# A change to a kernel

A Trainium2 kernel in Tile. Each change is traced through the code before it is run; then its result is given, and at the end why.

## The inputs

The reference program's inputs, by name, type and shape:

~~~text
x: float32 [4, 512, 512]
ctx_2048: float32 [4, 512, 512]
g_xattn: float32 [2]
g_ffn: float32 [2]
L0_xattn_w: float32 [512]
L0_xattn_u: float32 [512]
L0_ffn_w1: float32 [2048, 512]
L0_ffn_w2: float32 [2048, 512]
L0_ffn_w3: float32 [512, 2048]
L1_xattn_wq: float32 [512, 512]
L1_xattn_bq: float32 [512]
L1_xattn_wkv: float32 [1024, 512]
L1_xattn_bkv: float32 [1024]
L1_xattn_wp: float32 [512, 512]
L1_xattn_bp: float32 [512]
L1_ffn_gamma: float32 [512]
L1_ffn_W: float32 [512, 512]
~~~

## The kernel

This version passes the check below. Parts that the changes do not touch are left out, as marked.

~~~python
import math
from itertools import groupby
from contextlib import ExitStack
import concourse.bass as bass
import concourse.tile as tile
from concourse import mybir
from concourse.masks import make_identity
from concourse._compat import with_exitstack
F32 = mybir.dt.float32
F32R = mybir.dt.float32r
BF16 = mybir.dt.bfloat16
I8 = mybir.dt.int8
I32 = mybir.dt.int32
AF = mybir.ActivationFunctionType
ALU = mybir.AluOpType
AX = mybir.AxisListType
PSUM = bass.MemoryType.PSUM
DRAM = bass.MemoryType.DRAM
P = 128
MAGIC = 12582912.0
LN_EPS = 1e-5
RMS_EPS = 1e-6
NEG_INF = -1e38
# ... lines 24 to 45 left out
):
    nc = tc.nc
    NB, T, D = x.shape
    FF = w1.shape[0]
    NT, NC, NF = T // P, D // P, FF // D
    NH, DH = 16, 32
    NP = NH // 2
    QSCALE = 1.0 / math.sqrt(DH)
    GS = 64
    ROWS = 3
    NG = D // GS
    cp = ctx.enter_context(tc.tile_pool(name="const", bufs=1))
    st = ctx.enter_context(tc.tile_pool(name="state", bufs=4))
    sm = ctx.enter_context(tc.tile_pool(name="small", bufs=4))
    ring = ctx.enter_context(tc.tile_pool(name="ring", bufs=5))
    ff = ctx.enter_context(tc.tile_pool(name="ffn", bufs=2))
    wk = ctx.enter_context(tc.tile_pool(name="wkv", bufs=1))
    psum = {}
    dr = ctx.enter_context(tc.tile_pool(name="scratch", bufs=1, space=DRAM))
    ident = cp.tile([P, P], F32, name="ident")
    make_identity(nc, ident)
    identb = cp.tile([P, P], BF16, name="identb")
    nc.vector.tensor_copy(identb, ident)
    ones = cp.tile([P, P], F32, name="ones")
    nc.gpsimd.memset(ones, 1.0)
    comb = cp.tile([P, 2, DH], F32, name="comb")
# ... lines 72 to 78 left out
    magic = cp.tile([P, 2], F32, name="magic")
    nc.gpsimd.memset(magic[:, 0:1], MAGIC)
    nc.gpsimd.memset(magic[:, 1:2], -MAGIC)
    wqT = cp.tile([P, NC, D], BF16, name="wqT")
    wpT = cp.tile([P, NC, D], BF16, name="wpT")
    wfT = cp.tile([P, NC, D], BF16, name="wfT")
    gates = cp.tile([P, 4], F32, name="gates")
    wc = cp.tile([P, NC], F32, name="wc")
    uc = cp.tile([P, NC], F32, name="uc")
    wcn = cp.tile([P, NC], F32, name="wcn")
    ucn = cp.tile([P, NC], F32, name="ucn")
    bqc = cp.tile([P, NC], F32, name="bqc")
    bp_b = cp.tile([P, D], F32, name="bp_b")
    gamma_b = cp.tile([P, D], F32, name="gamma_b")
    sq = cp.tile([P, NC], F32, name="sq")
    swp_b = cp.tile([P, D], F32, name="swp_b")
    coef = cp.tile([P, 4], F32, name="coef")
    wD = [[dr.tile([P, NC, D], F32, name=f"wD{m}_{f}") for f in range(NF)] for m in range(3)]
    cD = [dr.tile([P, NC, T], F32, name=f"cD{b}") for b in range(NB)]
    kD = [[dr.tile([2, P, T], F32, name=f"kD{b}_{g}") for g in range(NC)] for b in range(NB)]
    vD = [dr.tile([P, NT, D], F32, name=f"vD{b}") for b in range(NB)]
    qD = [[dr.tile([2, P, T], F32, name=f"qD{b}_{g}") for g in range(NC)] for b in range(NB)]
    def psum_tile(name, tag, dtype=F32):
        pool, bufs = psum["now"]
        return pool.tile([P, D], dtype, name=name, tag=tag, bufs=bufs[tag])
    def bank(name, dtype=F32):
        return psum_tile(name, "m", dtype)
    def behind(ins, other):
        tc.add_manual_dep(
            ins.ins,
            other.ins.name,
            mybir.DependencyInfo(
                mybir.DependencyClass.NoSync, mybir.DependencyReason.DATA
            ),
        )
    turn = {"on": True}
    def in_turn(ins):
        if "on" in turn:
            if "ahead" in turn:
                behind(ins, turn["ahead"])
            turn["last"] = ins
        return ins
    def next_turn():
        if "last" in turn:
            turn["ahead"] = turn["last"]
    def matmul(*args, **kwargs):
        return in_turn(nc.tensor.matmul(*args, **kwargs))
    def transpose(*args):
        return in_turn(nc.tensor.transpose(*args))
    def blocks(a):
        return a.rearrange("p (c q) -> p c q", q=P)
    def bcast(row):
        return row.unsqueeze(0).to_broadcast([P, row.shape[0]])
    def columns(row):
        return row.rearrange("(c p) -> p c", p=P)
    def rsqrt(v, n):
        half = sm.tile([P, n], I32, name="rs_half", tag="rs_half")
        nc.vector.tensor_scalar(half, v.bitcast(I32), 1, None, ALU.logical_shift_right)
        y = sm.tile([P, n], F32, name="rs_y", tag="rs_y")
# ... lines 138 to 140 left out
        for _ in range(3):
            t = sm.tile([P, n], F32, name="rs_t", tag="rs_t")
            nc.vector.scalar_tensor_tensor(t, y, -0.5, v, ALU.mult, ALU.mult)
            nc.vector.tensor_tensor(t, t, y, ALU.mult)
            y2 = sm.tile([P, n], F32, name="rs_y", tag="rs_y")
# ... lines 146 to 148 left out
    def rsqrt_aside(v, n):
        half = sm.tile([P, n], I32, name="rs_half", tag="rs_half")
        nc.vector.tensor_scalar(half, v.bitcast(I32), 1, None, ALU.logical_shift_right)
        y = sm.tile([P, n], F32, name="rs_y", tag="rs_y")
# ... lines 153 to 155 left out
        for _ in range(3):
            t = sm.tile([P, n], F32, name="rs_t", tag="rs_t")
# ... lines 158 to 160 left out
            y2 = sm.tile([P, n], F32, name="rs_y", tag="rs_y")
# ... lines 162 to 164 left out
    def layernorm(xb, rms=False, tiles=range(NT), pinned=False):
        n = len(tiles)
        mv = sm.tile([P, n, 2], F32, name="mv", tag="mv")
        for i, t in enumerate(tiles):
            s6 = sm.tile([P, 6], F32, name="s6", tag="s6")
# ... lines 170 to 173 left out
        v = sm.tile([P, n], F32, name="ln_v", tag="ln_v")
# ... lines 175 to 180 left out
        r = sm.tile([P, 2, n], F32, name="ln_r", tag="ln_r", bufs=6)
# ... lines 182 to 184 left out
    def centred(dst, xb, r, t):
        nc.scalar.activation(dst, xb[:, t, :], AF.Identity, bias=r[t][1], scale=r[t][0])
    def centred_aside(dst, xb, r, t):
        nc.gpsimd.tensor_scalar(dst, xb[:, t, :], r[t][0], r[t][1], ALU.mult, ALU.add)
    def absmax(dst, src):
        nc.vector.tensor_reduce(dst, src, AX.X, ALU.max, apply_absolute_value=True)
    def quantise(dst, src, rscale, lo, hi=127.0):
        nc.vector.tensor_scalar(src, src, rscale, hi, ALU.mult, ALU.min)
        nc.vector.tensor_scalar(src, src, lo, MAGIC, ALU.max, ALU.add)
        nc.vector.tensor_scalar(dst, src, MAGIC, None, ALU.subtract)
    def int8_scale(s, r, amax):
        nc.vector.tensor_scalar(s, amax, 1.0 / 127.0, 1e-8, ALU.mult, ALU.max)
        nc.vector.reciprocal(r, s)
    def rounded(src, r):
        nc.scalar.activation(src, src, AF.Identity, bias=magic[:, 0:1], scale=r)
    def transposed_rows(dst, src):
        pt = bank("qr_ps")
        for c in range(NC):
            transpose(pt[:, c * P : (c + 1) * P], src[:, c * P : (c + 1) * P], ident)
        nc.scalar.activation(dst, blocks(pt), AF.Identity, bias=magic[:, 1:2])
    def in_steps(chains, delay):
        ahead = []
        for j, chain in enumerate(chains):
            lag = delay * j if isinstance(delay, int) else delay[j]
            ahead += [(k + lag, -j, chain) for k in range(10)]
        for _, group in groupby(sorted(ahead, key=lambda a: a[:2]), key=lambda a: a[0]):
            went = False
            for _, _, chain in group:
                went = next(chain, None) is not None or went
                next_turn()
            if went:
                yield
    def split(half, src, bias):
        nc.scalar.activation(half[:, 0, :], src, AF.Identity, bias=bias)
        nc.vector.scalar_tensor_tensor(
            half[:, 1, :], src, bias, half[:, 0, :].bitcast(F32), ALU.add, ALU.subtract
        )
    def vectors():
        for i, g in enumerate((g_xattn, g_ffn)):
            nc.sync.dma_start(out=gates[:, 2 * i : 2 * i + 2], in_=bcast(g))
        nc.scalar.activation(gates, gates, AF.Tanh)
        with nc.allow_non_contiguous_dma(reason="a few short vectors, once"):
            nc.sync.dma_start(out=wc, in_=columns(wkv_w))
            nc.sync.dma_start(out=uc, in_=columns(wkv_u))
            nc.sync.dma_start(out=bqc, in_=columns(bq))
        nc.vector.tensor_scalar(bqc, bqc, QSCALE, None, ALU.mult)
        nc.vector.tensor_scalar(wcn, wc, -1.0, None, ALU.mult)
        nc.vector.tensor_scalar(ucn, uc, -1.0, None, ALU.mult)
    class Weights:
        def __init__(self, pool):
            self.pool = pool
            self.raw, self.sign, self.wT, self.ints = {}, {}, {}, {}
            self.asum = cp.tile([P, 3, NF, NC], F32, name="asum")
            self.sp = cp.tile([P, NC], F32, name="sp")
        def load(self, key, src):
            wn = self.pool.tile([P, NC, D], F32, name="wn", tag="wn", bufs=2)
            nc.sync.dma_start(out=wn, in_=src.rearrange("(j p) c -> p j c", p=P))
            self.raw[key] = wn
# ... lines 243 to 255 left out
        def fetch(self, m, f):
            cut = slice(f * D, (f + 1) * D)
            self.load((m, f), (w1[cut, :], w2[cut, :], w3[:, cut])[m])
        def magnitudes(self, m, f, after=None):
            wn = self.raw.pop((m, f))
            for j in range(NC):
                ins = nc.scalar.activation(
                    wn[:, j, :],
                    wn[:, j, :],
                    AF.Abs,
                    accum_out=self.asum[:, m, f, j : j + 1],
                )
                if after is not None:
                    behind(ins, after)
        def signs(self, m, f, sums=True):
            sg = self.pool.tile([P, NC, D], BF16, name="sg", tag="sg", bufs=2)
            ins = nc.scalar.activation(sg, self.raw[m, f], AF.Sign)
            if f == 0 and m < 2:
                behind(ins, exps[NC - 1])
            self.sign[m, f] = sg
            if sums:
                self.magnitudes(m, f, ins)
            else:
                del self.raw[m, f]
        def turned(self, m, f):
            wT = ring.tile([P, NC, D], F32R, name="wT", tag="w")
            yield from self.transposed(
                self.sign.pop((m, f)), lambda c: wT[:, c, :], m + f if f else None
            )
            nc.sync.dma_start(out=wD[m][f], in_=wT.bitcast(F32))
            self.wT[m, f] = wT
        def mean_abs(self, sums, count):
            tot = bank("tot_ps")[:, 0:1]
            matmul(tot, lhsT=ones, rhs=sums, start=True, stop=True)
            m = sm.tile([P, 1], F32, name="mean", tag="mean")
            nc.vector.tensor_scalar(m, tot, 1.0 / count, None, ALU.mult)
            return m
        def mean(self, m):
            s = sm.tile([P, 1], F32, name="asum1", tag="asum1")
            nc.vector.tensor_reduce(
                s, self.asum[:, m].rearrange("p f j -> p (f j)"), AX.X, ALU.add
            )
            return self.mean_abs(s, FF * D)
        def up_scales(self):
            nc.vector.tensor_scalar(coef[:, 0:1], self.mean(0), 0.5, None, ALU.mult)
            nc.vector.tensor_tensor(coef[:, 1:2], coef[:, 0:1], self.mean(1), ALU.mult)
        def down_scale(self):
            nc.vector.tensor_tensor(coef[:, 2:3], self.mean(2), gates[:, 2:3], ALU.mult)
        def rounded(self, key):
            wn = self.raw.pop(key)
            am = sm.tile([P, NC], F32, name="w_am", tag="w_am")
            absmax(am, wn)
            s = sq if key == "q" else self.sp
            r = sm.tile([P, NC], F32, name="w_r", tag="w_r")
            int8_scale(s, r, am)
            wi = self.pool.tile([P, NC, D], BF16, name="wi", tag="sg", bufs=2)
            for j in range(NC):
                quantise(wi[:, j, :], wn[:, j, :], r[:, j : j + 1], -127.0)
            self.ints[key] = wi
            if key == "q":
                nc.vector.tensor_scalar(sq, sq, QSCALE, None, ALU.mult)
        def ternary_sums(self):
            wn = self.raw["f"]
            part = sm.tile([P, GS], F32, name="w_part", tag="w_part", bufs=1)
            self.fsum = fsum = cp.tile([P, 1], F32, name="fsum")
            pieces = wn.rearrange("p j c -> p (j c)").rearrange("p (a c) -> p a c", a=GS)
            nc.vector.tensor_reduce(part, pieces, AX.X, ALU.add, apply_absolute_value=True)
            nc.vector.tensor_reduce(fsum, part, AX.X, ALU.add)
        def ternary(self):
            wn = self.raw.pop("f")
            mf = self.mean_abs(self.fsum, D * D)
            nc.vector.tensor_scalar(mf, mf, 1e-5, None, ALU.add)
            nc.vector.tensor_scalar(
                coef[:, 3:4], mf, gates[:, 3:4], 1.0 / 127.0, ALU.mult, ALU.mult
            )
            rf = cp.tile([P, 1], F32, name="rf")
            nc.vector.reciprocal(rf, mf)
            wi = self.pool.tile([P, NC, D], BF16, name="wi", tag="sg", bufs=2)
            for j in range(NC):
                quantise(wi[:, j, :], wn[:, j, :], rf, -1.0, 1.0)
            self.ints["f"] = wi
        def ints_turned(self, key):
            dst = {"q": wqT, "p": wpT, "f": wfT}[key]
            yield from self.transposed(self.ints.pop(key), lambda c: dst[:, c, :], 0)
        def output_scales(self):
            pb = bank("pb_ps")
            for j in range(NC):
                full = self.pool.tile([P, P], F32, name="w_full", tag="w_full", bufs=2)
                nc.vector.tensor_copy(full, self.sp[:, j : j + 1].to_broadcast([P, P]))
                transpose(pb[:, j * P : (j + 1) * P], full, ident)
            nc.vector.tensor_scalar(swp_b, pb, gates[:, 1:2], None, ALU.mult)
            nc.sync.dma_start(out=bp_b, in_=bcast(bp))
            nc.vector.tensor_scalar(bp_b, bp_b, gates[:, 1:2], None, ALU.mult)
    class Context:
        def __init__(self, pool):
            self.pool = pool
            self.bkc = pool.tile([P, NC], F32, name="bkc")
            self.bv_b = gamma_b
            self.wkvT = pool.tile([P, NC, 2 * D], F32, name="wkvT")
            self.cT, self.cn, self.raw = {}, {}, []
            self.second = st.tile([P, NC, T], F32, name="cT1", tag="xb")
        def transposed(self, dst, src):
            pt = bank("ct_ps")
            for c in range(NC):
                transpose(pt[:, c * P : (c + 1) * P], src[:, c * P : (c + 1) * P], ident)
            nc.scalar.copy(dst, blocks(pt))
        def fetch(self, b):
            if b < 2:
                cn = [
                    ff.tile([P, 2, D], F32, name="cn", tag=("xp", "hr")[b], bufs=3 - b)
                    for _ in range(2)
                ]
            else:
                whole = self.pool.tile([P, NC, D], F32, name="cn", tag="wn", bufs=2)
                cn = [whole[:, 2 * h : 2 * h + 2, :] for h in range(2)]
            rows = cond[b].rearrange("(j p) c -> p j c", p=P)
            for h in range(2):
                nc.sync.dma_start(out=cn[h], in_=rows[:, 2 * h : 2 * h + 2, :])
            self.cn[b] = cn
        def load(self, b):
            if b == 1:
                cT = self.second
            else:
                cT = self.pool.tile([P, NC, T], F32, name=f"cT{b}", tag="cT")
            self.cT[b] = cT
            for t in range(NT):
                self.transposed(cT[:, :, t * P : (t + 1) * P], self.cn[b][t // 2][:, t % 2, :])
            del self.cn[b]
            if b > 1:
                nc.sync.dma_start(out=cD[b], in_=cT)
        def weights(self, i):
            wn = ring.tile([P, NC, D], F32, name="wkv_n", tag="w")
            half = wkv[i * D : (i + 1) * D, :]
            nc.sync.dma_start(out=wn, in_=half.rearrange("(j p) c -> p j c", p=P))
            self.raw.append(wn)
            if i:
                return
            with nc.allow_non_contiguous_dma(reason="a short vector, once"):
                nc.sync.dma_start(out=self.bkc, in_=columns(bkv[0:D]))
            nc.sync.dma_start(out=self.bv_b, in_=bcast(bkv[D : 2 * D]))
        def weights_turned(self, i):
            wn = self.raw[i]
            for j in range(NC):
                at = i * D + j * P
                self.transposed(self.wkvT[:, :, at : at + P], wn[:, j, :])
        def keys_values(self, b, tag):
            cT = self.cT[b]
            store = lambda: None
            for g in range(NC):
                kp = psum_tile("k_ps", tag)
# ... lines 406 to 413 left out
                half = self.pool.tile([P, 2, T], F32R, name="k_half", tag="k_half", bufs=2)
# ... lines 415 to 420 left out
            for t in range(NT):
# ... lines 422 to 430 left out
                V = self.pool.tile([P, D], F32, name="V", tag="k_half", bufs=2)
# ... lines 432 to 436 left out
    def load_batch(b):
        xb = st.tile([P, NT, D], F32, name=f"xb{b}", tag="xb")
        rows = x[b].rearrange("(t p) d -> p t d", p=P)
        if b:
            nc.sync.dma_start(out=xb, in_=rows)
        else:
            for t in range(NT):
                nc.sync.dma_start(out=xb[:, t, :], in_=rows[:, t, :])
        return xb
    exps = {}
    def wkv_layer(b, xb):
        kT = wk.tile([P, NC, T], F32, name=f"wk_k{b}", tag="wk_k")
# ... lines 449 to 453 left out
        for t in range(NT):
            if b or t == 0:
                xn = wk.tile([P, D], F32, name="wk_xn", tag="wk_v")
            else:
                xn = ff.tile([P, D], F32, name="wk_xn", tag="ff_a", bufs=3)
# ... lines 459 to 464 left out
        def chunk(c):
            def row(name):
                if b == 0 and c % 3:
                    return ff.tile([P, T + 1], F32, name=name, tag=(None, "ff_a", "xp")[c % 3], bufs=3)
                return wk.tile([P, T + 1], F32, name=name, tag=name)
            if b > 1:
                v = wk.tile([P, T], F32, name="wk_v", tag="wk_v")
# ... lines 472 to 479 left out
            if b == 0 and c < 3:
                e = ring.tile([P, 4, T], F32, name="wk_e", tag="w")
            else:
                e = wk.tile([P, 4, T], F32, name="wk_e", tag="wk_e")
# ... lines 484 to 536 left out
    def grouped(a):
        return a.rearrange("p (g c) -> p g c", c=GS)
    def quantised(src):
        s = sm.tile([P, NG], F32, name="qg_s", tag="qg_s")
        absmax(s, grouped(src))
        nc.vector.tensor_scalar(s, s, 1e-5, 1.0 / 127.0, ALU.max, ALU.mult)
        r = sm.tile([P, NG], F32, name="qg_r", tag="qg_r")
        nc.vector.reciprocal(r, s)
        qi = ff.tile([P, D], I8, name="qg_i", tag="qg_i", bufs=1)
# ... lines 546 to 548 left out
        qb = ff.tile([P, D], BF16, name="qg_b", tag="qg_b", bufs=1)
# ... lines 550 to 554 left out
    def parts(src, tag, bufs, pool=None):
        pt = bank("tp_ps")
        for c in range(NC):
            transpose(pt[:, c * P : (c + 1) * P], src[:, c * P : (c + 1) * P], ident)
        part = (pool or ff).tile([P, 2, D], F32R, name=tag, tag=tag, bufs=bufs)
        nc.scalar.copy(part[:, 0, :], pt)
        nc.vector.tensor_tensor(
            part[:, 1, :], pt, part[:, 0, :].bitcast(F32), ALU.subtract
        )
        return part
    def ffn_layer(xb, made=None):
# ... lines 566 to 568 left out
        def inputs(t):
            xn = ff.tile([P, D], F32, name="ff_xn", tag="ff_a", bufs=3)
            centred(xn, xb, r, t)
            hidden[t] = quantised(xn)
        def inputs_parts(t):
            last = t == 3 and made
            xparts[t] = parts(hidden.pop(t), "xp", 1 if last else 3, made.pool if last else None)
        def weights(m, f):
            if made:
                wT[m, f] = made.wT.pop((m, f))
            else:
                wT[m, f] = ring.tile([P, NC, D], F32R, name="wT", tag="w")
                nc.sync.dma_start(out=wT[m, f].bitcast(F32), in_=wD[m][f])
# ... lines 582 to 596 left out
        def gate(hp):
            z = ff.tile([P, D], F32, name="ff_z", tag="ff_a", bufs=3)
            nc.scalar.activation(z, hp, AF.Tanh, scale=coef[:, 0:1])
            nc.vector.scalar_tensor_tensor(z, z, 1.0, hp, ALU.add, ALU.mult)
            return z
        def gated(t, f, z, hp):
            nc.vector.scalar_tensor_tensor(z, hp, coef[:, 1:2], z, ALU.mult, ALU.mult)
            hidden[t, f] = quantised(z)
        def gate_parts(t, f):
            hparts[t, f] = parts(hidden.pop((t, f)), "hr", 2)
        def down(t, f):
# ... lines 608 to 612 left out
            for c in range(NC):
                for n in range(2):
                    matmul(
                        acc[t],
                        lhsT=part[:, n, c * P : (c + 1) * P],
                        rhs=wT[2, f][:, c, :],
                        start=(f == 0 and c == 0 and n == 0),
                        stop=(f == NF - 1 and c == NC - 1 and n == 1),
                    )
            if f == NF - 1:
# ... lines 623 to 625 left out
                )
        units = [
            (size * k + i, f) for k in range(NT // size) for f in range(NF) for i in range(size)
        ]
        for t in range(size):
# ... lines 631 to 633 left out
            yield
        for t in range(0 if size < NT else NT, size):
            inputs_parts(t)
            yield
        if not made:
            weights(0, 0)
            weights(1, 0)
        for n in range(len(units) + 2):
            now = n < len(units)
            if now:
                t, f = units[n]
                i = t % size
                if i == min(1, size - 1) and not made:
                    weights(2, f)
                after = units[n + 1] if n + 1 < len(units) else None
                if after and after[1] != f and not made:
                    weights(0, after[1])
                z = gate(up(t, f, 0))
            yield
            if n > 1:
                down(*units[n - 2])
            yield
            if size == NT and n + 1 < NT:
                inputs_parts(n + 1)
                next_turn()
            if now:
                gated(t, f, z, up(t, f, 1))
            if now and after and after[1] != f and not made:
                weights(1, after[1])
            yield
            if 0 < n <= len(units):
                gate_parts(*units[n - 1])
            if now and size < NT:
                next_turn()
                if (t, f) in ((0, 1), (1, 2)):
                    inputs(f + 1)
                elif (t, f) in ((1, 1), (1, 3)):
                    inputs_parts(2 if f == 1 else 3)
            if n < len(units) + 1:
                yield
    whole = {}
    def attention_layer(b, xb, pool, tiles=range(NT)):
        lo, n = tiles[0] * P, len(tiles) * P
        alone = b == NB - 1
        if b not in whole:
            whole[b] = (
                pool.tile([P, NC, T], BF16, name="at_xqT", tag="at_xqT", bufs=1),
                pool.tile([P, T], F32, name="at_sxb", tag="at_sxb", bufs=1),
                pool.tile([P, NT, D], F32, name="at_o", tag="at_o", bufs=1),
            )
        xqT, sxb, o_all = whole[b]
        def row(name, dtype=F32):
            return pool.tile([P, D], dtype, name=name, tag="at_row", bufs=ROWS)
        def prepared(t, r):
            xn = row("at_xn")
            centred_aside(xn, xb, r, t)
            s = sm.tile([P, 2], F32, name="at_s", tag="at_s")
            yield True
            absmax(s[:, 0:1], xn)
            int8_scale(s[:, 0:1], s[:, 1:2], s[:, 0:1])
            rounded(xn, s[:, 1:2])
            full = row("at_full")[:, 0:P]
            nc.gpsimd.tensor_scalar(full, ones, s[:, 0:1], None, ALU.mult)
            yield True
            transposed_rows(xqT[:, :, t * P : (t + 1) * P], xn)
            sp = bank("sx_ps")[:, 0:P]
            transpose(sp, full, ident)
            nc.scalar.copy(sxb[:, t * P : (t + 1) * P], sp)
            nc.gpsimd.tensor_tensor(xb[:, t, :], xb[:, t, :], bp_b, ALU.add)
            yield True
        for t in tiles[::2]:
            r = layernorm(xb, tiles=range(t, t + 2))
            yield from in_steps([prepared(t, r), prepared(t + 1, r)], 1)
        qR, kR, V, PT, sums, made, lanes, out_s = {}, {}, {}, {}, {}, {}, {}, {}
        def rows(a):
            return slice(DH * a, DH * (a + 1))
        def project(g):
            qp = bank("q_ps")[:, 0:n]
            for c in range(NC):
                matmul(
                    qp,
                    lhsT=wqT[:, c, g * P : (g + 1) * P],
                    rhs=xqT[:, c, lo : lo + n],
                    start=(c == 0),
                    stop=(c == NC - 1),
                )
            q = row("at_q")[:, 0:n]
            nc.vector.scalar_tensor_tensor(
                q, qp, sq[:, g : g + 1], sxb[:, lo : lo + n], ALU.mult, ALU.mult
            )
            half = [row("at_half", F32R)[:, 0:n] for _ in range(2)]
            bias = bqc[:, g : g + 1]
            nc.scalar.activation(half[0], q, AF.Identity, bias=bias)
            nc.vector.scalar_tensor_tensor(
                half[1], q, bias, half[0].bitcast(F32), ALU.add, ALU.subtract
            )
            for i in range(2):
                nc.sync.dma_start(out=qD[b][g][i, :, lo : lo + n], in_=half[i].bitcast(F32))
        def stack(dst, src, order):
            for a, i in enumerate(order):
                nc.sync.dma_start(
                    out=dst[rows(a), :, :].bitcast(F32),
                    in_=src[i].rearrange("(j p) t -> p j t", p=DH),
                )
        def pair(p):
            return slice(64 * (p % 2), 64 * (p % 2) + 64)
        def fetch_keys(p):
            resident[:] = resident[-1:] + [p]
            kR[p] = pool.tile([P, 2, T], F32R, name="at_kR", tag="at_kR")
            stack(kR[p], kD[b][p // 2][:, pair(p), :], (0, 1, 0, 1))
        def fetch_queries(k):
            p, h = units[k]
            qR[k] = pool.tile([P, 2, 2 * P], F32R, name="at_qR", tag="at_qR", bufs=3)
            at = lo + 2 * P * h
            stack(qR[k], qD[b][p // 2][:, pair(p), at : at + 2 * P], (0, 0, 1, 1))
        def fetch_values(g):
            V[g] = pool.tile([P, NT, P], F32, name="at_V", tag="at_V")
            nc.sync.dma_start(out=V[g], in_=vD[b][:, :, g * P : (g + 1) * P])
        units = [(p, h) for p in range(NP) for h in range(len(tiles) // 2)]
        if alone:
            units[-8:] = [(p, h) for h in range(2) for p in ((4, 5, 6, 7), (7, 4, 5, 6))[h]]
        resident = []
        def next_keys(k):
            for j in range(k + 1, len(units)):
                p = units[j][0]
                if p not in resident:
                    if resident[0] not in [u[0] for u in units[k + 1 : j]]:
                        fetch_keys(p)
                    return
        def scores(k, i, t):
            p, h = units[k]
            if k not in sums:
                sums[k] = sm.tile([P, 2, 2], F32, name="at_sum", tag="at_sum")
            at = t * P
            sp = psum_tile("s_ps", "hp")
            matmul(
                sp, lhsT=qR[k][:, i, at : at + P], rhs=kR[p][:, i, :], start=True, stop=True
            )
            nm = sm.tile([P, 1], F32, name="at_nm", tag="at_nm", bufs=8)
            nc.vector.tensor_reduce(nm, sp, AX.X, ALU.max, negate=True)
            lanes[k, i, t] = pool.tile([P, T], F32, name="at_P", tag="at_P", bufs=6)
            nc.scalar.activation(
                lanes[k, i, t],
                sp,
                AF.Exp,
                bias=nm,
                accum_out=sums[k][:, t, i : i + 1],
            )
        def turned(k, i, t):
            if k not in PT:
                PT[k] = pool.tile([P, 2, NT, 2 * P], F32, name="at_PT", tag="at_PT", bufs=1)
            w = lanes.pop((k, i, t))
            pt = psum_tile("pt_ps", "acc" if alone else "m")
            for m in range(NT):
                transpose(pt[:, m * P : (m + 1) * P], w[:, m * P : (m + 1) * P], ident)
            dst = PT[k][:, i, :, t * P : (t + 1) * P]
            if alone and i:
                made[k] = nc.vector.tensor_copy(dst, blocks(pt))
            else:
                made[k] = nc.scalar.copy(dst, blocks(pt))
        def values(k):
            p, h = units[k]
            acc = bank("o_ps")[:, 0 : 2 * P]
            for m in range(2):
                for i in range(2):
                    for a in range(2):
                        mm = matmul(
                            acc[rows(2 * i + a), :],
                            lhsT=V[p // 2][:, 2 * a + m, rows(2 * (p % 2) + i)],
                            rhs=PT[k][:, i, 2 * a + m, :],
                            start=(m == 0),
# ... lines 805 to 808 left out
            out_s[k] = pool.tile([P, 2 * P], F32, name="at_os", tag="at_os", bufs=1)
            nc.scalar.copy(out_s[k], acc)
        def collect(k):
            p, h = units[k]
            os = out_s.pop(k)
            pt = bank("ot_ps")[:, 0:P]
            for t in range(2):
                matmul(
                    pt[:, t * 64 : (t + 1) * 64],
                    lhsT=os[:, t * P : (t + 1) * P],
                    rhs=comb.rearrange("p i d -> p (i d)"),
                    start=True,
                    stop=True,
                )
            rt = sm.tile([P, 2, 2], F32, name="at_rt", tag="at_rt")
            nc.vector.reciprocal(rt, sums.pop(k))
            at = tiles[0] + 2 * h
            nc.vector.tensor_tensor(
                o_all[:, at : at + 2, p * 64 : p * 64 + 64].rearrange(
                    "p t (i d) -> p t i d", d=DH
                ),
                pt.rearrange("p (t i d) -> p t i d", i=2, d=DH),
                rt.unsqueeze(3).to_broadcast([P, 2, 2, DH]),
                ALU.mult,
            )
        project(0)
        fetch_keys(0)
        fetch_values(0)
        fetch_queries(0)
        yield
        project(1)
        fetch_queries(1)
        yield
        def project_out(t):
            s = sm.tile([P, 2], F32, name="at_s", tag="at_s")
            o = o_all[:, t, :]
            absmax(s[:, 0:1], o)
            int8_scale(s[:, 0:1], s[:, 1:2], s[:, 0:1])
            rounded(o, s[:, 1:2])
            yield True
            oqT = pool.tile([P, NC, P], BF16, name="at_oqT", tag="at_oqT")
            transposed_rows(oqT, o)
            yield True
            pp = bank("p_ps")
            for c in range(NC):
                matmul(
                    pp, lhsT=oqT[:, c, :], rhs=wpT[:, c, :], start=(c == 0), stop=(c == NC - 1)
                )
            y = row("at_y")
            nc.vector.scalar_tensor_tensor(y, pp, s[:, 0:1], swp_b, ALU.mult, ALU.mult)
            (nc.vector if alone else nc.gpsimd).tensor_tensor(
                xb[:, t, :], xb[:, t, :], y, ALU.add
            )
            yield True
        def together(chains):
            for _ in chains[0]:
                for chain in chains[1:]:
                    next(chain, None)
                next_turn()
                yield True
        def end(ts):
            yield from together([project_out(t) for t in ts])
            means, scale = statistics(xb, ts)
            yield from together([ternary(b, xb, pool, t, means, scale) for t in ts])
        ahead, behind_it = end((0, 1)), end((2, 3))
        def aside(k, i):
            for _ in range({(-3, 1): 1, (-2, 1): 1, (-1, 0): 2}.get((k - len(units), i), 0)):
                if alone:
                    next_turn()
                    next(ahead)
        for k in range(len(units) + 2):
            now, before = k < len(units), 0 < k <= len(units)
            for i in range(2):
                if now:
                    scores(k, i, 0)
            yield
            if k > 1:
                values(k - 2)
            next_turn()
            for i in range(2):
                if before:
                    turned(k - 1, i, 0)
            aside(k, 0)
            yield
            for i in range(2):
                if now:
                    scores(k, i, 1)
            yield
            for i in range(2):
                if before:
                    turned(k - 1, i, 1)
            next_turn()
            if k > 1:
                collect(k - 2)
            if now:
                p, h = units[k]
                next_keys(k)
                if h == 0 and p % 2 == 0 and p // 2 + 2 < NC:
                    next_turn()
                    project(p // 2 + 2)
                if p % 2 and h == (0 if alone else 1) and p // 2 + 1 < NC:
                    fetch_values(p // 2 + 1)
                if k + 2 < len(units):
                    fetch_queries(k + 2)
            aside(k, 1)
            yield
        if alone:
            for one in (ahead, behind_it, ahead):
                next_turn()
                next(one)
                yield
            yield from behind_it
        else:
            yield from in_steps([project_out(t) for t in tiles], 1)
    def statistics(xb, tiles):
        n = len(tiles)
        mv = sm.tile([P, n, 2], F32, name="mv", tag="mv")
        for i, t in enumerate(tiles):
            s6 = sm.tile([P, 6], F32, name="s6", tag="s6")
            nc.vector.bn_stats(s6, xb[:, t, :])
            nc.vector.bn_aggr(mv[:, i, :], s6)
        v = sm.tile([P, n], F32, name="ln_v", tag="ln_v")
        nc.vector.tensor_scalar(v, mv[:, :, 1], LN_EPS, RMS_EPS, ALU.add, ALU.mult)
        nc.vector.tensor_tensor(v, v, mv[:, :, 1], ALU.add)
        y = rsqrt_aside(v, n)
        m = sm.tile([P, n], F32, name="ln_m", tag="ln_m")
        nc.vector.tensor_scalar(m, mv[:, :, 0], -1.0, None, ALU.mult)
        at = {t: slice(i, i + 1) for i, t in enumerate(tiles)}
        return {t: m[:, at[t]] for t in tiles}, {t: y[:, at[t]] for t in tiles}
    def ternary(b, xb, pool, t, r, scale=None):
        last = b == NB - 1
        xn = pool.tile([P, D], F32, name="tf_xn", tag="at_row", bufs=ROWS)
        s = sm.tile([P, 3], F32, name="tf_s", tag="tf_s")
        if last:
            nc.vector.scalar_tensor_tensor(
                xn, xb[:, t, :], r[t], gamma_b, ALU.add, ALU.mult
            )
            absmax(s[:, 0:1], xn)
            nc.vector.tensor_scalar(s[:, 0:1], s[:, 0:1], scale[t], 1e-5, ALU.mult, ALU.add)
        else:
            centred_aside(xn, xb, r, t)
            nc.gpsimd.tensor_tensor(xn, xn, gamma_b, ALU.mult)
            yield True
            absmax(s[:, 0:1], xn)
            nc.vector.tensor_scalar(s[:, 0:1], s[:, 0:1], 1e-5, None, ALU.add)
        nc.vector.reciprocal(s[:, 1:2], s[:, 0:1])
        if last:
            nc.vector.tensor_scalar(
                s[:, 1:2], s[:, 1:2], scale[t], 127.0, ALU.mult, ALU.mult
            )
        else:
            nc.vector.tensor_scalar(s[:, 1:2], s[:, 1:2], 127.0, None, ALU.mult)
        nc.vector.tensor_tensor(s[:, 2:3], s[:, 0:1], coef[:, 3:4], ALU.mult)
        rounded(xn, s[:, 1:2])
        yield True
        xT = pool.tile([P, NC, P], BF16, name="tf_xT", tag="at_oqT")
        transposed_rows(xT, xn)
        yield True
        fp = bank("f_ps")
        for c in range(NC):
            matmul(fp, lhsT=xT[:, c, :], rhs=wfT[:, c, :], start=(c == 0), stop=(c == NC - 1))
        xt = xb[:, t, :]
        nc.vector.scalar_tensor_tensor(xt, fp, s[:, 2:3], xt, ALU.mult, ALU.add)
        nc.sync.dma_start(out=out[b, t * P : (t + 1) * P, :], in_=xt)
        yield True
    def ternary_layer(b, xb, pool):
        r = layernorm(xb, rms=True)
        yield from in_steps([ternary(b, xb, pool, t, r) for t in range(NT)], 1)
    def next_batch(b):
        xs[b] = load_batch(b)
        yield
        yield from wkv_layer(b, xs[b])
    def late(make):
        yield from make()
    def place(line):
        k = line["step"]
        for start, end, steps in line["parts"]:
            if k < steps:
                at = start + (end - start) * k / steps
                return (math.floor(at * SLOTS) + 0.8) / SLOTS if line["aside"] else at
            k -= steps
        return end
    def run(until):
        while lines:
            now = min(lines, key=place)
            if place(now) > until:
                return
            try:
                next(now["gen"])
                now["step"] += 1
                next_turn()
            except StopIteration:
                lines.remove(now)
    lines = []
    SLOTS = NT * NF + 1
    def line(gen, *parts, aside=False):
        lines.append({"gen": gen, "parts": parts, "step": 0, "aside": aside})
    xs = {}
    with (
        tc.tile_pool(name="boot", bufs=1) as boot,
        tc.tile_pool(name="boot_ps", bufs=1, space=PSUM) as boot_ps,
    ):
# ... lines 1011 to 1013 left out
        def event(place, *calls):
            def once():
                for call in calls:
                    call()
                yield
            line(once(), (place, place, 1))
        def at_us(us):
            return 0.3 * us / 88.0
        def at_unit(n):
            return 0.3 + 0.67 * n / 16.0
        xs[0] = load_batch(0)
        vectors()
        context.weights(0)
        context.fetch(0)
        context.weights(1)
        context.fetch(1)
        line(
            wkv_layer(0, xs[0]),
            (at_us(3.0), at_us(9.0), 4),
            (at_us(11.0), at_us(15.0), 4),
# ... lines 1034 to 1058 left out
        ):
            event(at_us(fetch), lambda m=m, f=f: made.fetch(m, f))
            do = made.magnitudes if f else made.signs
            event(at_us(use), lambda m=m, f=f, do=do: do(m, f))
        for m, us in ((0, 49.0), (1, 58.0)):
            line(made.turned(m, 0), (at_us(us), at_us(us + 8.0), 4))
        event(at_unit(-0.05), made.up_scales)
        for m, f, load, sign, end in (
            (2, 0, -0.4, 0.5, 1.6),
            (0, 1, 0.5, 1.5, 2.6),
# ... lines 1069 to 1076 left out
        ):
            event(at_unit(load), lambda m=m, f=f: made.fetch(m, f))
            event(at_unit(sign), lambda m=m, f=f: made.signs(m, f, m == 2))
            line(made.turned(m, f), (at_unit(end - 0.8), at_unit(end + 0.1), 4))
        event(at_unit(12.0), made.down_scale)
        for b, load, over, start in ((2, 0.7, 2.0, 3.6), (3, 9.0, 9.75, 9.8)):
            event(at_unit(load), lambda b=b: context.fetch(b))
            event(at_unit(over), lambda b=b: context.load(b))
            line(
                late(lambda b=b: context.keys_values(b, "m")),
                (at_unit(start + 0.2), at_unit(start + 6.0), 8),
            )
        for key, w, load in (("q", wq, 11.0), ("p", wp, 12.1), ("f", wf, 13.3)):
            event(at_unit(load), lambda key=key, w=w: made.load(key, w))
            if key == "f":
                event(at_unit(load + 0.8), made.ternary_sums)
                event(at_unit(load + 1.2), made.ternary)
            else:
                event(at_unit(load + 1.0), lambda key=key: made.rounded(key))
            line(made.ints_turned(key), (at_unit(load + 1.6), at_unit(load + 2.4), 4))
        event(at_unit(14.7), made.output_scales)
        line(
            late(lambda: ffn_layer(xs[0], made)),
            (at_us(67.0), at_us(70.0), 3),
            (at_us(76.0), at_us(76.0), 1),
            (at_unit(0), at_unit(16), 64),
            (at_unit(16), at_unit(16.4), 7),
        )
        line(next_batch(1), (at_unit(0.5), at_unit(0.5), 1), (at_unit(0.6), at_unit(0.6), 1), (at_unit(2.0), at_unit(5.0), 4), (at_unit(5.0), at_unit(14.0), 32))
        for b in (2, 3):
            line(
                next_batch(b),
                (b - 1.0 - 4.2 / SLOTS, b - 1.0 - 4.2 / SLOTS, 1),
                (b - 1.0 - 3.2 / SLOTS, b - 1.0 - 3.2 / SLOTS, 1),
                (b - 1.0 + 1.8 / SLOTS, b - 1.0 + 5.8 / SLOTS, 4),
                (b - 1.0 + 5.05 / SLOTS, b - 1.0 + 13.05 / SLOTS, 32),
            )
        run(0.99)
    nc.sync.dma_start(out=gamma_b, in_=bcast(gamma))
    ps = ctx.enter_context(tc.tile_pool(name="ps", bufs=1, space=PSUM))
    psum["now"] = ps, {"m": 3, "hp": 3, "acc": 2}
    at = ctx.enter_context(tc.tile_pool(name="att", bufs=2))
    for b in range(NB):
        if b:
            early = (0.99, 1.0, 4) if b == 1 else (b - 0.19, b - 0.1, 3), (b - 0.08, b, 1)
            line(
                late(lambda b=b: ffn_layer(xs[b])),
                *((early[0],) if b == 1 else early),
                (b, b + 16 / SLOTS, 64),
                (b + 16 / SLOTS, b + 17.75 / SLOTS, 7),
            )
        start = b + 1 + 4.95 / SLOTS
        end = start + 18 / SLOTS
        line(
            late(lambda b=b: attention_layer(b, xs[b], at)),
            (b + 1.0 if b == 0 else b + 0.7, b + 1.03 if b == 0 else b + 0.9, 4),
            (b + 1 + 1.7 / SLOTS, b + 1 + 3.7 / SLOTS, 4),
            (b + 1 + 3.75 / SLOTS, b + 1 + 4.35 / SLOTS, 2),
            (start, end, 72),
            (end, end + 2.4 / SLOTS, 6),
            (end + 2.4 / SLOTS, end + 3.4 / SLOTS, 4),
        )
        if b < NB - 1:
            line(
                late(lambda b=b: ternary_layer(b, xs[b], at)),
                (end + (3 if b < NB - 2 else 4.5) / SLOTS, end + (8 if b < NB - 2 else 12) / SLOTS, 7),
                aside=True,
            )
    run(NB + 9)
_INS = [
    "x",
    "ctx_2048",
    "g_xattn",
    "g_ffn",
# ... lines 1151 to 1164 left out
def kernel(**inputs):
    import numpy as _np
    import concourse.bacc as _bacc
    from concourse.bass_utils import run_bass_kernel_spmd as _run
    nc = _bacc.Bacc("TRN2", target_bir_lowering=False, num_devices=1)
    arrays, args = {}, []
    for name in _INS:
        a = _np.ascontiguousarray(inputs[name])
        arrays[f"in_{name}_dram"] = a
        args.append(
            nc.dram_tensor(
# ... lines 1176 to 1179 left out
    args.append(nc.dram_tensor("out_0_dram", shape, F32, kind="ExternalOutput").ap())
# ... lines 1181 to 1185 left out
~~~

## The check

Each version is built for the chip and then run in the instruction-level simulator with its race detector on. The run must end, and the outputs must be finite and agree with the reference within bounds. A version can fail by a data race, a semaphore race, a deadlock, NaN or inf, wrong values, a read of memory that it has not written, or a refusal by the build. The simulator fills memory that was never written with NaN and refuses most reads of bytes that still belong to an earlier tile. Tile gives a tile its slot at its first write; tiles of one tag take their slots in the order in which the code first writes them, while other ready work may be reordered; a deadlock over slots is found when the kernel is built.

## Change 1, to the kernel above

~~~diff
--- before.py
+++ after.py
@@ -340,9 +340,11 @@
         def output_scales(self):
             pb = bank("pb_ps")
             for j in range(NC):
-                full = self.pool.tile([P, P], F32, name="w_full", tag="w_full", bufs=2)
-                nc.vector.tensor_copy(full, self.sp[:, j : j + 1].to_broadcast([P, P]))
-                transpose(pb[:, j * P : (j + 1) * P], full, ident)
+                transpose(
+                    pb[:, j * P : (j + 1) * P],
+                    self.sp[:, j : j + 1].to_broadcast([P, P]),
+                    ident,
+                )
             nc.vector.tensor_scalar(swp_b, pb, gates[:, 1:2], None, ALU.mult)
             nc.sync.dma_start(out=bp_b, in_=bcast(bp))
             nc.vector.tensor_scalar(bp_b, bp_b, gates[:, 1:2], None, ALU.mult)
@@ -679,9 +681,16 @@
             whole[b] = (
                 pool.tile([P, NC, T], BF16, name="at_xqT", tag="at_xqT", bufs=1),
                 pool.tile([P, T], F32, name="at_sxb", tag="at_sxb", bufs=1),
-                pool.tile([P, NT, D], F32, name="at_o", tag="at_o", bufs=1),
-            )
-        xqT, sxb, o_all = whole[b]
+            )
+        xqT, sxb = whole[b]
+        def o_all():
+            if (b, "o") not in whole:
+                if alone:
+                    o = ring.tile([P, NT, D], F32, name="at_o", tag="w")
+                else:
+                    o = pool.tile([P, NT, D], F32, name="at_o", tag="at_o", bufs=1)
+                whole[b, "o"] = o
+            return whole[b, "o"]
         def row(name, dtype=F32):
             return pool.tile([P, D], dtype, name=name, tag="at_row", bufs=ROWS)
         def prepared(t, r):
@@ -692,12 +701,10 @@
             absmax(s[:, 0:1], xn)
             int8_scale(s[:, 0:1], s[:, 1:2], s[:, 0:1])
             rounded(xn, s[:, 1:2])
-            full = row("at_full")[:, 0:P]
-            nc.gpsimd.tensor_scalar(full, ones, s[:, 0:1], None, ALU.mult)
             yield True
             transposed_rows(xqT[:, :, t * P : (t + 1) * P], xn)
             sp = bank("sx_ps")[:, 0:P]
-            transpose(sp, full, ident)
+            transpose(sp, s[:, 0:1].to_broadcast([P, P]), ident)
             nc.scalar.copy(sxb[:, t * P : (t + 1) * P], sp)
             nc.gpsimd.tensor_tensor(xb[:, t, :], xb[:, t, :], bp_b, ALU.add)
             yield True
@@ -738,7 +745,6 @@
         def pair(p):
             return slice(64 * (p % 2), 64 * (p % 2) + 64)
         def fetch_keys(p):
-            resident[:] = resident[-1:] + [p]
             kR[p] = pool.tile([P, 2, T], F32R, name="at_kR", tag="at_kR")
             stack(kR[p], kD[b][p // 2][:, pair(p), :], (0, 1, 0, 1))
         def fetch_queries(k):
@@ -749,17 +755,9 @@
         def fetch_values(g):
             V[g] = pool.tile([P, NT, P], F32, name="at_V", tag="at_V")
             nc.sync.dma_start(out=V[g], in_=vD[b][:, :, g * P : (g + 1) * P])
-        units = [(p, h) for p in range(NP) for h in range(len(tiles) // 2)]
-        if alone:
-            units[-8:] = [(p, h) for h in range(2) for p in ((4, 5, 6, 7), (7, 4, 5, 6))[h]]
-        resident = []
-        def next_keys(k):
-            for j in range(k + 1, len(units)):
-                p = units[j][0]
-                if p not in resident:
-                    if resident[0] not in [u[0] for u in units[k + 1 : j]]:
-                        fetch_keys(p)
-                    return
+        halves = len(tiles) // 2
+        ahead = 3 - halves
+        units = [(p, h) for p in range(NP) for h in range(halves)]
         def scores(k, i, t):
             p, h = units[k]
             if k not in sums:
@@ -824,7 +822,7 @@
             nc.vector.reciprocal(rt, sums.pop(k))
             at = tiles[0] + 2 * h
             nc.vector.tensor_tensor(
-                o_all[:, at : at + 2, p * 64 : p * 64 + 64].rearrange(
+                o_all()[:, at : at + 2, p * 64 : p * 64 + 64].rearrange(
                     "p t (i d) -> p t i d", d=DH
                 ),
                 pt.rearrange("p (t i d) -> p t i d", i=2, d=DH),
@@ -832,16 +830,26 @@
                 ALU.mult,
             )
         project(0)
-        fetch_keys(0)
-        fetch_values(0)
-        fetch_queries(0)
+        if not alone:
+            fetch_keys(0)
+            fetch_values(0)
+            fetch_queries(0)
         yield
         project(1)
-        fetch_queries(1)
+        if not alone:
+            fetch_queries(1)
         yield
+        if alone:
+            fetch_keys(0)
+            fetch_queries(0)
+            yield
+            fetch_keys(1)
+            fetch_values(0)
+            fetch_queries(1)
+            yield
         def project_out(t):
             s = sm.tile([P, 2], F32, name="at_s", tag="at_s")
-            o = o_all[:, t, :]
+            o = o_all()[:, t, :]
             absmax(s[:, 0:1], o)
             int8_scale(s[:, 0:1], s[:, 1:2], s[:, 0:1])
             rounded(o, s[:, 1:2])
@@ -866,16 +874,11 @@
                     next(chain, None)
                 next_turn()
                 yield True
-        def end(ts):
+        def end():
+            ts = tiles
             yield from together([project_out(t) for t in ts])
             means, scale = statistics(xb, ts)
             yield from together([ternary(b, xb, pool, t, means, scale) for t in ts])
-        ahead, behind_it = end((0, 1)), end((2, 3))
-        def aside(k, i):
-            for _ in range({(-3, 1): 1, (-2, 1): 1, (-1, 0): 2}.get((k - len(units), i), 0)):
-                if alone:
-                    next_turn()
-                    next(ahead)
         for k in range(len(units) + 2):
             now, before = k < len(units), 0 < k <= len(units)
             for i in range(2):
@@ -888,7 +891,6 @@
             for i in range(2):
                 if before:
                     turned(k - 1, i, 0)
-            aside(k, 0)
             yield
             for i in range(2):
                 if now:
@@ -902,22 +904,19 @@
                 collect(k - 2)
             if now:
                 p, h = units[k]
-                next_keys(k)
-                if h == 0 and p % 2 == 0 and p // 2 + 2 < NC:
-                    next_turn()
-                    project(p // 2 + 2)
-                if p % 2 and h == (0 if alone else 1) and p // 2 + 1 < NC:
+                if h == 0:
+                    if p + ahead < NP:
+                        fetch_keys(p + ahead)
+                    if p % 2 == 0 and p // 2 + 2 < NC:
+                        next_turn()
+                        project(p // 2 + 2)
+                if h == halves - 1 and p % 2 and p // 2 + 1 < NC:
                     fetch_values(p // 2 + 1)
                 if k + 2 < len(units):
                     fetch_queries(k + 2)
-            aside(k, 1)
             yield
         if alone:
-            for one in (ahead, behind_it, ahead):
-                next_turn()
-                next(one)
-                yield
-            yield from behind_it
+            yield from end()
         else:
             yield from in_steps([project_out(t) for t in tiles], 1)
     def statistics(xb, tiles):
@@ -937,7 +936,11 @@
         return {t: m[:, at[t]] for t in tiles}, {t: y[:, at[t]] for t in tiles}
     def ternary(b, xb, pool, t, r, scale=None):
         last = b == NB - 1
-        xn = pool.tile([P, D], F32, name="tf_xn", tag="at_row", bufs=ROWS)
+        free = b > NB - 3
+        if free:
+            xn = ff.tile([P, D], F32, name="tf_xn", tag="ff_a", bufs=3)
+        else:
+            xn = pool.tile([P, D], F32, name="tf_xn", tag="at_row", bufs=ROWS)
         s = sm.tile([P, 3], F32, name="tf_s", tag="tf_s")
         if last:
             nc.vector.scalar_tensor_tensor(
@@ -961,7 +964,10 @@
         nc.vector.tensor_tensor(s[:, 2:3], s[:, 0:1], coef[:, 3:4], ALU.mult)
         rounded(xn, s[:, 1:2])
         yield True
-        xT = pool.tile([P, NC, P], BF16, name="tf_xT", tag="at_oqT")
+        if free:
+            xT = ring.tile([P, NC, P], BF16, name="tf_xT", tag="w")
+        else:
+            xT = pool.tile([P, NC, P], BF16, name="tf_xT", tag="at_oqT")
         transposed_rows(xT, xn)
         yield True
         fp = bank("f_ps")
@@ -1127,20 +1133,45 @@
             )
         start = b + 1 + 4.95 / SLOTS
         end = start + 18 / SLOTS
-        line(
-            late(lambda b=b: attention_layer(b, xs[b], at)),
-            (b + 1.0 if b == 0 else b + 0.7, b + 1.03 if b == 0 else b + 0.9, 4),
-            (b + 1 + 1.7 / SLOTS, b + 1 + 3.7 / SLOTS, 4),
-            (b + 1 + 3.75 / SLOTS, b + 1 + 4.35 / SLOTS, 2),
-            (start, end, 72),
-            (end, end + 2.4 / SLOTS, 6),
-            (end + 2.4 / SLOTS, end + 3.4 / SLOTS, 4),
-        )
         if b < NB - 1:
             line(
+                late(lambda b=b: attention_layer(b, xs[b], at)),
+                (b + 1.0 if b == 0 else b + 0.7, b + 1.03 if b == 0 else b + 0.9, 4),
+                (b + 1 + 1.7 / SLOTS, b + 1 + 3.7 / SLOTS, 4),
+                (b + 1 + 3.75 / SLOTS, b + 1 + 4.35 / SLOTS, 2),
+                (start, end, 72),
+                (end, end + (2.4 if b < NB - 2 else 3.6) / SLOTS, 6),
+            )
+            line(
                 late(lambda b=b: ternary_layer(b, xs[b], at)),
-                (end + (3 if b < NB - 2 else 4.5) / SLOTS, end + (8 if b < NB - 2 else 12) / SLOTS, 7),
+                *(
+                    ((end + 3 / SLOTS, end + 8 / SLOTS, 7),)
+                    if b < NB - 2
+                    else ((end + 4 / SLOTS, end + 11 / SLOTS, 7),)
+                ),
                 aside=True,
+            )
+            continue
+        def on(n):
+            return b + 1 + (3.951 + n) / SLOTS
+        for h in range(2):
+            n = 8 * h + 0.001 * h
+            rows, queries = (
+                ((b + 0.7, b + 0.9, 4), (b + 15.8 / SLOTS, b + 17.8 / SLOTS, 2)),
+                ((on(0.8), on(4.8), 4), (on(4.9), on(5.7), 2)),
+            )[h]
+            line(
+                late(lambda b=b, h=h: attention_layer(b, xs[b], at, range(2 * h, 2 * h + 2))),
+                rows,
+                queries,
+                (on(n - 2.15 + h * 0.95), on(n - 0.19), 1),
+                (on(n - 0.19), on(n - 0.19), 1),
+                (on(n), on(n + 10), 40),
+                *(
+                    ((on(n + 9.8), on(n + 12.8), 6),)
+                    if h
+                    else ((on(9.8), on(9.8), 1), (on(12.0), on(15.0), 3), (on(15.9), on(17.9), 2))
+                ),
             )
     run(NB + 9)
 _INS = [
~~~

### Trace

1. Hunks in order. (a) `output_scales`: tile `w_full` and its copy go; the transpose reads `self.sp[:, j : j + 1].to_broadcast([P, P])`. (b) `whole[b]` holds only `xqT`, `sxb`; `o_all()` makes `at_o` lazily, in `ring` tag "w" when `alone`. (c) `prepared`: `at_full` goes; the transpose reads broadcast `s[:, 0:1]`. (d) `resident`/`next_keys` go; `ahead = 3 - halves`. (e) `collect` and `project_out` call `o_all()`. (f) Lone batch: keys, queries and values are fetched in two extra steps. (g) `end` runs over `tiles`; `aside` goes. (h) Fetch conditions use `halves`. (i) `ternary` with b > 1: `xn` from `ff_a`, `xT` from ring "w". (j) Lines: batch 2 tail retimed; batch 3 becomes two attention generators, tiles 0-1 and 2-3.

2. Broadcast operands. `s[:, 0:1].to_broadcast([P, P])` keeps dim 0 as 128 partitions and steps 0 along the free dimension. The Trainium skill (SBUF page) says partitions come from dim 0 and later dims are element steps, which this form respects. The result is sp[i, j] = s[j], as from `full`. `s[:, 0:1]` is written by `int8_scale` one step earlier, and `sp` by `rounded("p")` before `output_scales` (at 14.7 against 13.1). The dtype is F32, matching `ident`. The skill does not speak of step 0 on a TensorE operand in particular.

3. Step counts for batch 3. `in_steps` over two chains of three yields at lag 1 gives 4, `project` 2, fetches 1+1, the loop (8+2)*4 = 40, and `end` 3+3 = 6. Both lines list 4, 2, 1, 1, 40, 6 (half 0's tail is 1+3+2). Aligned.

4. Common clock: x, with place = on(x) and SLOTS = 17 (NF is 4, as the unit tests on f = 3 imply). Half 0 runs unit k at x = k, half 1 at 8.001 + k. Batch 2 runs unit k at x = k - 16.001. Hence half 0's unit 0 sits just after batch 2's k = 16, and half 1's just after half 0's k = 8.

5. `at_kR`, 2 slots. Half 0 fetches key 0 at -2.15, which is batch 2's k = 13.851; kR[6] was last read at 13.5. Key 1 comes at 15.811, and kR[7] was last read at 15.5. In the loop, p+2 is fetched at p+0.75 after scores(p) ended at p+0.5. Half 1: key 0 at 6.801 against half 0's unit 6 at 6.5; key 1 at 7.811 against 7.5. For batches 0-2, `ahead` is 1, and p+1 replaces p-1, already finished. Closed.

6. `at_qR`, 3 slots: half 0 q0 replaces batch 2's q13 (read at 13.5, fetched over at 13.851), q1 replaces q14. Half 1 q0 at 6.801 replaces q5, and q1 at 7.811 replaces q6. Closed. Data: `project(2)` runs at p = 0 and `project(3)` at p = 2; `fetch_queries(4)` comes at k = 2 and `fetch_queries(6)` at k = 4. The qD columns lo..lo+255 are written before each read, with lo = 0 or 256.

7. `at_V`, 2 slots: half 0 V1 at 1.75 replaces batch 2's V[3], last read by values(15) at k = 17.25, x = 1.249. V2 at 3.75 follows values(1) at 3.25. Half 1 V0 at 7.811 follows values(5) at 7.25; V1 at 9.751 follows values(7) at 9.25. `at_PT`, one slot: half 0's first `turned` at 1.25 follows x = 1.249; half 1's at 9.251 follows 9.25. Lanes: four live, plus two, is six. Closed.

8. `o_all`. For batch 3, tiles 0-1 are filled by half 0's `collect` (last at 9.75) and read from 9.8; tiles 2-3 by half 1 (17.751), read from 17.8. Its ring tile is NT*D*4 = 8 KiB per partition, the size of `wT`. The ring's FFN users end at 4 + 0.75/17, x below 0. The first write is at 2.75; later "w" tiles are short-lived `tf_xT`, four from batch 2 and four from batch 3, with four other slots. The allocator takes slots from a free pool, so `at_o` does not block them. For batch 1 into 2, `at_o` is last read at 7.55 slots past the batch start and rewritten at 7.7. Closed.

9. `at_row`, 3 slots. Half 1's `prepared` runs at x = 0.8, 1.8, 2.8, 3.8: xn2 lives 0.8-2.8, xn3 1.8-3.8. Half 0's `project(3)` at 2.75 wants q, half[0] and half[1] while both live. Does it lock? q takes the free slot and empties its bank. The transposes of xn2 at 2.8 need only a PSUM "m" bank; they free xn2 for half[0]. half[1] then waits for xn3's transposes at 3.8.

10. What must run before 3.8? Batch 2's `project_out` (steps at 1.999 + 0.6j) issues pp0 at 3.199 and pp1 at 3.799; their `at_y` rows queue behind half[1], so two of three "m" banks stay held. The third serves values(1), collect, the chain-2 transposes and then xn3's. `turned` uses "acc", scores "hp". The PE order edges reach only matmuls whose operands are ready. xn3 is released, half[1] proceeds, then y0 and y1. No cycle.

11. `at_s`, 4 slots: order s2 (1.8), p0, p1, s3 (2.8), then p2 after s2 is freed at 2.8. p3 at 3.799 waits while p0, p1, s3, p2 are held; xn3's transposes do not need p3, since s3 is already written. After 3.8 s3 is freed. Closed.

12. `ff_a`, 3 slots: batch 2's ternary runs at x = 5.849 to 11.849, at most three `xn` live, since chain 0's last read precedes chain 3's first write. Half 0's ternary starts at 14, half 1's at 19.3. `at_oqT`: two tiles at 12-13, two in half 1. Closed.

13. Dependencies on xb: half 1's layernorm starts at x = 0.8, after FFN 3 (x = -3.2). Ternary of half 0 touches tiles 0-1 only. The unseen part of `values` may use `made[k]`, which is per generator and set by `turned(k)` first. `ffn_layer`, `values` and others are partly left out; nothing rests on them here.

14. Weighing: growth is nil (`w_full` and `at_full` go). The tightest new place is the row and bank chain of steps 9-10, closed by xn3's transposes needing only the third "m" bank. What remains is the builder's view of a zero-step transpose operand. The forecast is a pass.

Verdict before the run: it passes the check (chance of passing: 77 in 100).

### Result

The version passed the check. It also gave the right result on a Trainium2 chip.

## Why change 1 passed

A near version deadlocked:

~~~text
DeadlockException: Deadlock detected!
Tile at_o_9384 (needed by I-10695, InstTensorTensor from kernel.py::817) is waiting for a slot of tag 'at_o' (without tag= or offset=, a tile's tag is its name) of pool 'att' (bufs=1); all of that tag's slots are held by at_o_6830.
Tile at_half_10709 (needed by I-10711, InstTensorScalarPtr from kernel.py::727) is waiting for a slot of tag 'at_row' of pool 'att' (bufs=3); all of that tag's slots are held by at_half_10708, at_q_10706, at_xn_10605.
[cut]
~~~

From that version to this one:

~~~diff
--- before.py
+++ after.py
@@ -682,7 +682,14 @@
                 pool.tile([P, NC, T], BF16, name="at_xqT", tag="at_xqT", bufs=1),
                 pool.tile([P, T], F32, name="at_sxb", tag="at_sxb", bufs=1),
-                pool.tile([P, NT, D], F32, name="at_o", tag="at_o", bufs=1),
-            )
-        xqT, sxb, o_all = whole[b]
+            )
+        xqT, sxb = whole[b]
+        def o_all():
+            if (b, "o") not in whole:
+                if alone:
+                    o = ring.tile([P, NT, D], F32, name="at_o", tag="w")
+                else:
+                    o = pool.tile([P, NT, D], F32, name="at_o", tag="at_o", bufs=1)
+                whole[b, "o"] = o
+            return whole[b, "o"]
         def row(name, dtype=F32):
             return pool.tile([P, D], dtype, name=name, tag="at_row", bufs=ROWS)
@@ -816,5 +823,5 @@
             at = tiles[0] + 2 * h
             nc.vector.tensor_tensor(
-                o_all[:, at : at + 2, p * 64 : p * 64 + 64].rearrange(
+                o_all()[:, at : at + 2, p * 64 : p * 64 + 64].rearrange(
                     "p t (i d) -> p t i d", d=DH
                 ),
@@ -843,5 +850,5 @@
         def project_out(t):
             s = sm.tile([P, 2], F32, name="at_s", tag="at_s")
-            o = o_all[:, t, :]
+            o = o_all()[:, t, :]
             absmax(s[:, 0:1], o)
             int8_scale(s[:, 0:1], s[:, 1:2], s[:, 0:1])
~~~

The riskiest place is the first `collect` of batch 3's half 0. Counting `on(x)`, it runs at x = 2.75, while batch 2 still reads its own `at_o`: its tail of six steps over 3.6 slots starts at 1.999, and the last `transposed_rows(oqT, o)` falls at 4.399. The line that keeps this right is `o = ring.tile([P, NT, D], F32, name="at_o", tag="w")`. FFN's ring users end near x = -3.2, so the tile's slot waits for nothing in batch 2.

The near version took that tile from `att` with `bufs=1`. Its message shows the result: `at_o_9384`, needed by I-10695, waits for `at_o_6830`, and `at_half_10709` waits for `at_row` held by `at_half_10708`, `at_q_10706` and `at_xn_10605`. The message is cut, so the rest is likely: the blocked `collect` keeps its "m" bank, batch 2's first `pp` tile (3.199) keeps another because its `at_y` queues behind `at_half_10709`, the next `collect` (3.75, before the second `pp` at 3.799) writes the same `at_o` and keeps the third, and the transposes that would free `at_xn_10605` find no bank. The rule, one slot and first writes in code order, comes from the code, the check's text and the message. The kernel before the change rewrote `at_o` at 7.7, after batch 2's last read at 7.55.

The trace in hindsight. The forecast was right. Steps 9 and 10 decided it: they found the same `at_row` wait that the near version's message shows, and ruled out a cycle through the "m" banks because the third bank can serve `collect`. Step 8 puts `at_o` in a free ring slot, which is what makes that true, but it checks only batches 1 into 2 (7.55 before 7.7) and never sets batch 3's first write, 2.75, against batch 2's last read, 4.399. Step 10's "The PE order edges reach only matmuls whose operands are ready" was asserted without a count; the build shows only that these edges cause no deadlock in this version. The pass and the chip run settle the doubt about the zero-step transpose operand. Step 13 left the omitted lines of `values` unread.

To carry over. When a change starts one batch's attention before the previous batch's tail ends, compare the first write and the last read of every one-slot tile, and follow which PSUM bank a blocked write would keep.
